# A change to a kernel

A Trainium2 kernel in raw Bass. Each change is traced through the code before it is run; then its result is given, and at the end why.

## The inputs

From the reference program:

~~~python
kernel_name = 'mk_conv_attn_hybrid_d2_conv_nhwc512_r4_dab20a'
~~~

The reference program's inputs, by name, type and shape:

~~~text
x: float32 [32, 16, 32, 128]
L0_conv_coalition: int32 [16]
L0_conv_masks: int32 [5, 16, 16]
L0_conv_agent_temporal_mask: int32 [32, 32]
L0_conv_emb_W: float32 [16, 128]
L0_conv_Wq: float32 [128, 128]
L0_conv_bq: float32 [128]
L0_conv_Wk: float32 [128, 128]
L0_conv_bk: float32 [128]
L0_conv_Wv: float32 [128, 128]
L0_conv_bv: float32 [128]
L0_conv_Wo: float32 [128, 128]
L0_conv_bo: float32 [128]
L1_attn_Wq: float32 [128, 128]
L1_attn_bq: float32 [128]
L1_attn_Wk: float32 [128, 128]
L1_attn_bk: float32 [128]
L1_attn_Wv: float32 [128, 128]
L1_attn_bv: float32 [128]
L1_ffn_router_w: float32 [128, 8]
L1_ffn_router_b: float32 [8]
L1_ffn_gate_up_proj: float32 [8, 128, 512]
L1_ffn_gate_up_proj_bias: float32 [8, 512]
L1_ffn_down_proj: float32 [8, 256, 128]
L1_ffn_down_proj_bias: float32 [8, 128]
~~~

## The kernel

This version passes the check below. Parts that the changes do not touch are left out, as marked.

~~~python
from contextlib import ExitStack
import numpy as np
import concourse.bass as bass
from concourse import mybir
F32, F16, BF16, I32 = mybir.dt.float32, mybir.dt.float16, mybir.dt.bfloat16, mybir.dt.int32
ALU = mybir.AluOpType
ACT = mybir.ActivationFunctionType
AX = mybir.AxisListType
P = 128
B, A, T, C = 32, 16, 32, 128
H, HD = 8, 16
S = 5
TILES = A * T // P
TOK = A * T
PAIRS = B // 2
# ... lines 16 to 22 stand in the diff
REGION = B * TOK + BLOCK
BLOCKS = 2 * B * TOK // BLOCK + E
TURN = 8
TURNS = BLOCKS // TURN
NOW = TURN + 2
ROW = C + 4
LN_STEPS, ROUTE_STEPS, PLACE_STEPS = 7, 22, 15
NO_SLOT = 1e6
HALF = 64
CONST = {}
def _constants():
    parts, at = {0: [], 1: []}, [0, 0]
    def put(late, name, a):
        full = np.zeros((P, a.shape[1]), np.float32)
        full[: a.shape[0]] = a
        CONST[name] = (at[late], a.shape[1])
        at[late] += a.shape[1]
        parts[late].append(full)
    r = np.arange(P)
# ... lines 42 to 47 stand in the diff
    put(1, "before", (r[:, None] < r[None, :]) * 1.0)
    put(1, "rank_of", np.tile(float(E) - np.arange(E), (P, 8)))
    put(1, "region", np.tile(np.arange(E) * float(REGION), (P, 8)))
    put(1, "block_no", np.tile(np.arange(BLOCKS) * 1.0, (P, 1)))
    tok = np.arange(B)[None, :, None] * TOK + r[:, None, None] * TILES + np.arange(TILES)[None, None, :]
    put(1, "slot1", (2.0 * tok + 1).reshape(P, -1))
    return np.concatenate(parts[0], 1), np.concatenate(parts[1], 1)
EARLY, LATE = _constants()
class Named(dict):
    def __getattr__(self, name):
        return self[name]
def const(cst, name):
    at, n = CONST[name]
    return cst[:, at:at + n]
def need(eng, sem, count):
    if isinstance(count, int) and count <= 0:
        return
    eng.wait_ge(sem, count)
def most(count, top):
    return min(count, top) if isinstance(count, int) else count
def pipelined(eng, steps, depth, unroll, work):
    def body(m, n):
        for together in work:
            running = []
            for stage, f, *args in together if isinstance(together, list) else [together]:
                if not isinstance(m, int) or 0 <= m - stage < steps:
                    running.append(f(m - stage, (n - stage) % unroll, *args) or iter(()))
            while running:
                for one in running[:2]:
                    if next(one, "end") == "end":
                        running.remove(one)
    for m in range(depth):
        body(m, m)
    with eng.Fori(0, (steps - depth) // unroll) as turn:
        for n in range(depth, depth + unroll):
            body(unroll * turn + n, n)
    for m in range(steps, steps + depth - 1):
        body(m, m)
def agent_attention(nc, cst, resid, ones16, x, coalition, masks, emb_W, Wq, bq, Wk, bk, Wv, bv, Wo, bo, consts):
    with ExitStack() as ctx:
        def sb(name, shape, dt=F32):
            return ctx.enter_context(nc.sbuf_tensor(name, shape, dt))
# ... lines 90 to 157 stand in the diff
        @block.sync
        def _(sp):
            sp.dma_start(cst[:], consts).then_inc(s.consts_in, 16)
# ... lines 161 to 167 stand in the diff
            for g, loaded in enumerate(r_in):
                part = slice(GROUP * g, GROUP * (g + 1))
                sp.dma_start(resid[:, part, :], x_tok[part].rearrange("b p c -> p b c")).then_inc(loaded, 16)
            def second_pass(m):
                for u in range(2):
                    need(sp, s.xT_psum, 2 * m + u - 1)
                    sp.dma_start(xb[:, u, :], x_tok[2 * m + u]).then_inc(x_in[u], 16)
            second_pass(0)
            with sp.Fori(1, PAIRS) as m:
                second_pass(m)
        @block.gpsimd
        def _(pool):
            g = nc.gpsimd
            g.memset(half[:], -0.5).then_inc(s.half_set, 1)
            pool.wait_ge(s.coal_in, 16)
            g.indirect_dma_start(emb16[:], None, emb_W, bass.IndirectOffsetOnAxis(ap=coal[:], axis=0)).then_inc(s.emb_in, 16)
# ... lines 184 to 308 stand in the diff
            t = nc.tensor
            def first(g):
                pe.wait_ge(r_in[g], 16)
                for b in range(GROUP * g, GROUP * (g + 1)):
                    need(pe, s.gst_done, b - 3)
                    for j in range(TILES):
                        last = t.transpose(ps[:, b % 4, j * P:(j + 1) * P], resid[:, b, j * P:(j + 1) * P], ident)
                    last.then_inc(s.gT_psum, 1)
            pe.wait_ge(s.consts_in, 16)
            first(0)
            pe.wait_ge(s.setup_v, 4)
            t.matmul(ps[:, 4, 0:S * A], mrep[:], ident[0:S * A, 0:S * A], start=True, stop=True).then_inc(s.setup_pe, 1)
# ... lines 321 to 327 stand in the diff
            pe.wait_ge(s.gst_done, B)
            for q in range(A):
                last = t.transpose(ps[0:HALF, q // 4, (q % 4) * P:(q % 4 + 1) * P], msum[:, q, :], ident)
            last.then_inc(s.setup_pe, 1)
            pe.wait_ge(s.gsum_done, 1)
            t.matmul(ps[:, 7, 0:2 * B], group, gsum[:].rearrange("p n b -> p (n b)"), start=True, stop=True).then_inc(s.gmean_psum, 1)
            pe.wait_ge(s.spread_done, 1)
            def xT(k, ring, u):
                b = 2 * k + u
                need(pe, x_in[u], 16 * k + 16)
# ... lines 338 to 441 stand in the diff
        def _(dve):
            v = nc.vector
            steps = [0]
            def step(ins):
                ins.then_inc(s.setup_v, 1)
                steps[0] += 1
                dve.wait_ge(s.setup_v, steps[0])
            dve.wait_ge(s.consts_in, 16)
            dve.wait_ge(s.masks_in, 16)
            step(v.memset(ones16[:], 1.0))
            step(v.tensor_scalar(mflt[:], mraw[:], 0.0, None, ALU.is_gt))
# ... lines 453 to 468 stand in the diff
            step(v.tensor_tensor(brow[:], ps[0:1, 6, 0:C], bo_row[:], ALU.add))
            step(v.tensor_scalar(brow[:], brow[:], WS, None, ALU.mult))
            row = brow[:].rearrange("p (o c) -> p o c", o=1).to_broadcast([1, TILES, C])
            hi, lo = (bo_hl[r:r + 1, :].rearrange("p (o c) -> p o c", o=TILES) for r in (0, 32))
            step(v.tensor_copy(hi, row))
            step(v.tensor_copy(lo, row))
            step(v.tensor_tensor(brow[:], brow[:], bo_hl[0:1, 0:C], ALU.subtract))
            step(v.tensor_copy(lo, row))
            for b in range(B):
                dve.wait_ge(s.gT_psum, b + 1)
                v.bn_stats(gst6[:, b, :], ps[:, b % 4, :]).then_inc(s.gst_done, 1)
            dve.wait_ge(s.gst_done, B)
            even, dev_even, odd, dev_odd = (gst6[:, :, n] for n in (1, 2, 4, 5))
            step(v.tensor_tensor(gtmp[:, 0, :], even, even, ALU.mult))
            step(v.tensor_tensor(gtmp[:, 1, :], odd, odd, ALU.mult))
            step(v.tensor_tensor(gtmp[:, 1, :], gtmp[:, 0, :], gtmp[:, 1, :], ALU.add))
            step(v.tensor_tensor(gtmp[:, 0, :], dev_even, dev_odd, ALU.add))
            step(v.scalar_tensor_tensor(gsum[:, 1, :], gtmp[:, 0, :], 2.0 / TOK, gtmp[:, 1, :], ALU.mult, ALU.add))
# ... lines 487 to 495 stand in the diff
            v.tensor_copy(gmean[:].rearrange("p n b -> p (n b)"), ps[:, 7, 0:2 * B]).then_inc(s.gst_done, 1)
            dve.wait_ge(s.gst_done, B + 1)
            step(v.tensor_tensor(gtmp[:, 0, :], gmean[:, 0, :], gmean[:, 0, :], ALU.mult))
            v.scalar_tensor_tensor(gtmp[:, 1, :], gmean[:, 1, :], GN_EPS, gtmp[:, 0, :], ALU.add, ALU.subtract).then_inc(s.gvar_done, 1)
            dve.wait_ge(s.rstd_done, 1)
            step(v.scalar_tensor_tensor(nmr[:], gmean[:, 0, :], -1.0, rstd[:], ALU.mult, ALU.mult))
            step(v.tensor_tensor(shift[:], embT[:].rearrange("p (o a) -> p o a", o=1).to_broadcast([P, B, A]),
                                 nmr[:].rearrange("p (b o) -> p b o", o=1).to_broadcast([P, B, A]), ALU.add))
# ... lines 504 to 542 stand in the diff
                v.reciprocal(recip[:].rearrange("p n g -> p (n g)"), bank_d).then_inc(s.recip_done, 1)
            def add(k, ring, u):
# ... lines 545 to 556 stand in the diff
    def step(ins, wait=True):
        ins.then_inc(sem, 1)
        done[0] += 1
        if wait:
            eng.wait_ge(sem, base + done[0])
    return step
def woven_chain(eng, sem, base):
    done = [0]
    def step(ins, wait=True):
        ins.then_inc(sem, 1)
        done[0] += 1
        count = base + done[0]
        yield
        if wait:
            eng.wait_ge(sem, count)
    return step
def token_mixer(nc, cst, resid, ones16, ident, late, ffn, rows_dram, Wq, bq, Wk, bk, Wv, bv, router_w, router_b,
# ... lines 574 to 576 left out
    with ExitStack() as ctx:
        def sb(name, shape, dt=F32):
            return ctx.enter_context(nc.sbuf_tensor(name, shape, dt))
# ... lines 580 to 592 left out
        half = sb("m_half", [P, 8])
# ... lines 594 to 616 left out
        ps = ctx.enter_context(nc.psum_tensor("m_ps", [P, 8, TOK], F32))
        bank_x, bank_q, banks_kv, bank_s, banks_o, bank_r = ps[:, 0], ps[:, 1], ps[:, 2:4], ps[:, 4], ps[:, 5:7], ps[:, 7]
# ... lines 619 to 626 left out
        def _(sp):
            sp.dma_start(cst[:], late).then_inc(s.late_in, 16)
            sp.dma_start(wq[:], Wq).then_inc(s.small_in, 16)
            sp.dma_start(wkv[:, 0, :], Wk).then_inc(s.small_in, 16)
            sp.dma_start(wkv[:, 1, :], Wv).then_inc(s.small_in, 16)
            sp.dma_start(wr[:], router_w).then_inc(s.small_in, 16)
            sp.dma_start(bq_col[:], bq.rearrange("(c o) -> c o", o=1)).then_inc(s.small_in, 16)
            sp.dma_start(bkv_f[:, 0, :], bk.rearrange("(o c) -> o c", o=1)).then_inc(s.small_in, 16)
            sp.dma_start(bkv_f[:, 1, :], bv.rearrange("(o c) -> o c", o=1)).then_inc(s.small_in, 16)
            sp.dma_start(rb[:], router_b.rearrange("(o e) -> o e", o=1).to_broadcast([P, E])).then_inc(s.small_in, 16)
            sp.dma_start(w1_f[:], gate_up.rearrange("e c i -> c e i")).then_inc(s.w1_in, 16)
            sp.dma_start(w2_f[:], down.rearrange("e (n i) c -> i e n c", n=2)).then_inc(s.w2_in, 16)
            sp.dma_start(b1_f[:], gate_up_bias.rearrange("(o e) i -> o (e i)", o=1)).then_inc(s.b_in, 16)
            sp.dma_start(b2_f[:], down_bias.rearrange("(o e) c -> o (e c)", o=1)).then_inc(s.b_in, 16)
            sp.wait_ge(s.set_v, 10)
            sp.dma_start(rows_dram[E * REGION:E * REGION + BLOCK].rearrange("(n p) w -> p n w", p=P), ffn["nobody"][:]).then_inc(s.nobody_in, 16)
            sp.wait_ge(s.table, 2)
            for e in range(E):
                row = sp.value_load(ffn["tail_i"][0:1, e:e + 1], min_val=e * REGION, max_val=(e + 1) * REGION - BLOCK)
                sp.dma_start(rows_dram[bass.ds(row, BLOCK)].rearrange("(n p) w -> p n w", p=P), ffn["nobody"][:]).then_inc(s.nobody_in, 16)
            sp.wait_ge(s.nobody_in, 16 * (E + 1))
        @block.gpsimd
        def _(pool):
            g = nc.gpsimd
            g.memset(half[:], -0.5).then_inc(s.set_g, 1)
# ... lines 652 to 654 left out
            def biases_low(k, ring):
# ... lines 656 to 658 left out
                g.tensor_tensor(b1_f[:], b1_f[:], b1_row[0:1, :], ALU.subtract).then_inc(s.bl_done, 1)
                g.tensor_tensor(b2_f[:], b2_f[:], b2_row[0:1, :], ALU.subtract).then_inc(s.bl_done, 1)
# ... lines 661 to 668 left out
            def send(k, ring, u):
                slot = 2 * ring + u
# ... lines 671 to 680 left out
        def _(act):
            a = nc.scalar
            act.wait_ge(s.small_in, 16 * 8)
            def weights(k, ring):
# ... lines 685 to 716 left out
            def q(k, ring, u):
                b = 2 * k + u
                need(act, s.q_psum, b + 1)
                need(act, s.qf_done, b)
                a.activation(ef[:, 0, :], bank_q, ACT.Exp, bias=bq_col[:]).then_inc(s.qe_done, 1)
                a.activation(rf[:, 0, :], bank_q, ACT.Relu, bias=bq_col[:]).then_inc(s.qe_done, 1)
# ... lines 723 to 736 left out
            def hi(k, ring, u):
                d, slot = 2 * k + u, 2 * ring + u
                need(act, s.norm2, d + 1)
                need(act, s.rows_out, 16 * 16 * (k - 1))
                dst = rows[:, slot].bitcast(F16)[:, :, 0:C]
# ... lines 742 to 750 left out
        def _(pe):
            t = nc.tensor
            pe.wait_ge(s.set_v, 13)
            def xT(k, ring, u):
# ... lines 755 to 759 left out
                for j in range(TILES):
                    last = t.transpose(bank_x[:, j * P:(j + 1) * P], xn[:, u, j * P:(j + 1) * P], ident)
                last.then_inc(s.xT, 1)
            def q(k, ring, u):
                b = 2 * k + u
                need(pe, s.xt_done, b + 1)
                need(pe, s.qe_done, 2 * b)
                t.matmul(bank_q, wq[:], xt[:, u, :], start=True, stop=True).then_inc(s.q_psum, 1)
            def k_v(k, ring, u):
# ... lines 769 to 771 left out
                for n in range(2):
                    t.matmul(banks_kv[:, n], ones16[0:64, :], bkv_hl[:].rearrange("p i c -> p (i c)"), start=True, stop=False)
                    for i in range(2):
                        j = 2 * n + i
                        last = t.matmul(banks_kv[:, n, i * 2 * C:(i + 1) * 2 * C], xt[:, u, j * P:(j + 1) * P],
                                        wkv[:].rearrange("p w c -> p (w c)"), start=False, stop=i == 1)
                last.then_inc(s.kv_psum, 1)
            def sums(k, ring, u):
# ... lines 780 to 783 left out
                for j in range(TILES):
                    last = t.matmul(bank_s[:, 0:C + 2], kf[:, u, j * P:(j + 1) * P], vo[:, u, j, :], start=j == 0, stop=j == TILES - 1)
                last.then_inc(s.s_psum, 1)
            def outs(k, ring, u):
# ... lines 788 to 791 left out
                for j in range(TILES):
                    last = t.matmul(banks_o[:, j // 2, (j % 2) * 256:(j % 2) * 256 + C + H], qf[:, u, j * P:(j + 1) * P], kv[:, u, :],
                                    start=True, stop=True)
                last.then_inc(s.o_psum, 1)
            def xT2(k, ring, u):
# ... lines 797 to 799 left out
                for j in range(TILES):
                    last = t.transpose(bank_r[:, j * P:(j + 1) * P], xn2[:, u, j * P:(j + 1) * P], ident)
                last.then_inc(s.xT2, 1)
            def logits(k, ring, u):
# ... lines 804 to 806 left out
                for j in range(TILES):
                    n = (u * TILES + j) * E
                    last = t.matmul(bank_x[:, n:n + E], xt2[:, u, j * P:(j + 1) * P], wr[:], start=True, stop=True)
# ... lines 810 to 823 left out
        def _(dve):
# ... lines 825 to 837 left out
            step(v.tensor_copy(before16[:], const(cst, "before")))
# ... lines 839 to 851 left out
            def stats(k, ring, n, sem):
# ... lines 853 to 857 left out
                for u in range(2):
                    for j in range(TILES):
                        ins = v.bn_stats(st6[:, n, u * TILES + j, :], resid[:, b + u, j * C:(j + 1) * C])
# ... lines 861 to 871 left out
            def norm(k, ring, u, n, dst, pow_done, done):
# ... lines 873 to 879 left out
                for j in range(TILES):
                    i = u * TILES + j
                    ins = v.tensor_scalar(dst[:, u, j * C:(j + 1) * C], resid[:, b, j * C:(j + 1) * C],
# ... lines 883 to 912 left out
            def lo(k, ring, u):
                d, slot = 2 * k + u, 2 * ring + u
# ... lines 915 to 918 left out
            def route(k, ring):
                step = woven_chain(dve, s.route, ROUTE_STEPS * k)
                need(dve, s.lg_psum, 2 * k + 2)
                shape = [P, 8, E]
                wide = lambda ap: ap.rearrange("p (n o) -> p n o", o=1).to_broadcast(shape)
                rank3 = rank_of.rearrange("p (n e) -> p n e", e=E)
                bias = rb[:].rearrange("p (o e) -> p o e", o=1).to_broadcast(shape)
# ... lines 926 to 939 left out
            def placed(k, ring):
                d, slot = 2 * k, 2 * ring
# ... lines 942 to 1021 left out
def experts(nc, ident, ffn, rows_dram, res_dram):
    w1_hl, b1_hl, w2_hl, b2_hl = ffn["w1_hl"], ffn["b1_hl"], ffn["w2_hl"], ffn["b2_hl"]
    with ExitStack() as ctx:
        def sb(name, shape, dt=F32):
            return ctx.enter_context(nc.sbuf_tensor(name, shape, dt))
        ident16 = sb("e_ident16", [P, P], F16)
        ones16 = sb("e_ones16", [P, BLOCK], F16)
# ... lines 1029 to 1039 left out
        ps = ctx.enter_context(nc.psum_tensor("e_ps", [P, 8, 2 * BLOCK], F32))
# ... lines 1041 to 1171 left out
            def low(k, i, j):
                need(dve, s.hh_done, k + 1)
                need(dve, s.y_psum, k - 1)
                v.tensor_tensor(hid_hl[:, i % 2, 1].rearrange("p q c -> p (q c)"), hid[:, i % 2],
                                hid_hl[:, i % 2, 0].rearrange("p q c -> p (q c)"), ALU.subtract).then_inc(s.hl_done, 1)
# ... lines 1177 to 1212 left out
def build(nc, t):
    rows_dram = nc.dram_tensor("rows", (E * REGION + BLOCK, ROW), F32, kind="Internal").ap()
    res_dram = nc.dram_tensor("results", (2 * B * TOK, C), F32, kind="Internal").ap()
    with ExitStack() as ctx:
        def sb(name, shape, dt=F32):
            return ctx.enter_context(nc.sbuf_tensor(name, shape, dt))
        early = sb("early", [P, EARLY.shape[1]])
        resid = sb("resid", [P, B, TOK])
        ones16 = sb("ones16", [P, P], F16)
# ... lines 1222 to 1233 left out
        ident = const(early, "ident")
# ... lines 1235 to 1253 left out
~~~

## The check

Each version is built for the chip and then run in the instruction-level simulator with its race detector on. The run must end, and the outputs must be finite and agree with the reference within bounds. A version can fail by a data race, a semaphore race, a deadlock, NaN or inf, wrong values, a read of memory that it has not written, or a refusal by the build. The simulator fills memory that was never written with NaN and refuses most reads of bytes that still belong to an earlier tile.

## Change 1, to the kernel above

~~~diff
--- before.py
+++ after.py
@@ -16,7 +16,6 @@
 GROUP = 4
 WS = 64.0
 GN_EPS, LN_EPS, ATT_EPS = 1e-5, 1e-5, 1e-6
-ON_DVE = 7
 TABLE_STEP = 18
 E, I = 8, 256
 BLOCK = 256
@@ -42,6 +41,8 @@
     put(0, "ident", np.eye(P))
     put(0, "block8", r[:, None] // HD == np.arange(H)[None, :])
     put(0, "group", (r[:, None] // 4 == r[None, :] // 4) / 8.0)
+    put(0, "parity", (r[:, None] // HD) % 2 == np.arange(2)[None, :])
+    put(0, "pair_of", r[:, None] // (2 * HD) == np.arange(4)[None, :])
     put(0, "eye_qk", np.tile(np.eye(A), (S, 1)))
     put(1, "block_kv", (r[:, None] // HD == r[None, :] // HD) / float(TOK))
     put(1, "block_ks", (r[:, None] // HD == np.arange(H)[None, :]) / float(TOK))
@@ -90,68 +91,54 @@
         def sem(name):
             return ctx.enter_context(nc.semaphore(name))
         x_tok = x.rearrange("b a (tl j) c -> b (a tl) (j c)", j=TILES)
-        arena = sb("arena", [P, 2 * 2 * 2 * TOK * H], F16)
-        carved = [0]
-        def carve(shape, dt=F32):
-            n = int(np.prod(shape[1:])) * 2
-            at = carved[0]
-            carved[0] += n
-            ap = arena[0:shape[0], at:at + n].bitcast(dt)
-            if len(shape) == 3:
-                ap = ap.rearrange("p (m n) -> p m n", m=shape[1])
-            return ap
         ident, group, block8 = const(cst, "ident"), const(cst, "group"), const(cst, "block8")
-        wstage = carve([P, 4, C])
-        w_f = carve([P, 4, C])
-        w_hl = sb("w_hl", [P, 2, 4, C], F16)
+        parity, pair_of = const(cst, "parity"), const(cst, "pair_of")
+        w_f = sb("w_f", [P, 4, C])
         bias0 = sb("bias0", [P, 4])
+        bq_par = sb("bq_par", [P, 2])
+        bk_pair = sb("bk_pair", [P, 4])
         bo_row = sb("bo_row", [1, C])
         brow = sb("brow", [1, C])
         bo_hl = sb("bo_hl", [64, TOK], F16)
+        inv16 = sb("inv16", [64, P], F16)
         emb16 = sb("emb16", [A, C])
         embT = sb("embT", [P, A])
         coal = sb("coal", [A, 1], I32)
         shift = sb("shift", [P, B, A])
-        gst6 = carve([P, B, 6])
-        gsum = carve([P, 2, B])
-        gmean = carve([P, 2, B])
-        gtmp = carve([P, 2, B])
-        half = carve([P, B])
+        gst6 = sb("gst6", [P, B, 6])
+        gsum = sb("gsum", [P, 2, B])
+        gmean = sb("gmean", [P, 2, B])
+        gtmp = sb("gtmp", [P, 2, B])
+        half = sb("half", [P, B])
         rstd = sb("rstd", [P, B])
-        nmr = carve([P, B])
-        mraw = carve([S * A, A], I32)
-        mflt = carve([S * A, A])
-        mrep = carve([S * A, H, A])
-        mkq = carve([P, S, A])
+        nmr = sb("nmr", [P, B])
+        mraw = sb("mraw", [S * A, A], I32)
+        mflt = sb("mflt", [S * A, A])
+        mrep = sb("mrep", [S * A, H, A])
+        mkq = sb("mkq", [P, S, A])
         msum = sb("msum", [P, A, HALF])
-        mspread = sb("mspread", [P, A // 2, P], BF16)
-        bd = arena[:].rearrange("p (n u l g h q) -> p n u l g h q", n=2, u=2, l=2, h=H, q=A)
-        bdq, bdp = bd[:, 0], bd[:, 1]
+        mspread = sb("mspread", [P, A // 2, P])
         xb = sb("xb", [P, 2, TOK])
         xi = sb("xi", [P, 2, TOK])
-        xhl = sb("xhl", [P, 2, 2, TOK], F16)
-        t32 = sb("t32", [P, 4, TOK])
-        qhl = sb("qhl", [P, 2, 2, TOK], F16)
-        khl = sb("khl", [P, 2, 2, TOK], F16)
-        vhl = sb("vhl", [P, 6, 2, TOK], F16)
+        qm = sb("qm", [P, 2, T, 2, A])
+        km = sb("km", [P, 2, T, 4, A])
+        v32 = sb("v32", [P, 6, TOK])
+        vm = sb("vm", [P, 2, TILES * H, 4, HD])
         sm = sb("sm", [P, 2, TOK])
         rmax = sb("rmax", [P, 2, T])
         pt = sb("pt", [P, 2, TOK])
-        phl = sb("phl", [P, 2, 2, TOK], F16)
+        pm = sb("pm", [P, 2, TILES * H, 2, A])
         recip = sb("recip", [P, A // 2, 2 * TILES * H])
-        rparts = sb("rparts", [P, 3, A // 2, 2 * TILES * H], BF16)
         o32 = sb("o32", [P, 2, TOK])
-        othl = sb("othl", [P, 2, 2, TOK], F16)
+        ot32 = sb("ot32", [P, 2, TOK])
         ps = ctx.enter_context(nc.psum_tensor("ps", [P, 8, TOK], F32))
         bank_xy, bank_q, bank_k, bank_vo, bank_s, bank_t, bank_d = (ps[:, n, :] for n in range(7))
         s = Named({n: sem(n) for n in """
             consts_in weights_in masks_in coal_in emb_in r0_in r1_in r2_in r3_in r4_in r5_in r6_in r7_in x0_in x1_in
             setup_v spread_done half_set setup_pe gT_psum gst_done gvar_done gsum_done gmean_psum rstd_done
-            xT_psum xi_done xh_done xl_done q_psum k_psum v_psum q32_done qh_done ql_done k32_done kh_done
-            kl_done v32_done vh_done vl_done bdq_done s_psum rmax_done sm_done e_done et_psum et_done d_psum
-            recip_done rh_done rest_done rm_done rl_done bdq_rest_done bdp_rest_done w_psum p_done ph_done pl_done
-            bdp_done o_psum o32_done ot_psum ot32_done oth_done
-            otl_done y_psum x1_done out_done""".split()})
+            xT_psum xi_done q_psum k_psum v_psum q0_done q1_done km_done v32_done vm_done
+            s_psum rmax_done sm_done e_done et_psum et_done d_psum recip_done w_psum pm_done
+            o_psum o32_done ot_psum ot32_done y_psum x1_done""".split()})
         x_in = [s.x0_in, s.x1_in]
         r_in = [s.r0_in, s.r1_in, s.r2_in, s.r3_in, s.r4_in, s.r5_in, s.r6_in, s.r7_in]
         block = ctx.enter_context(nc.Block())
@@ -161,7 +148,7 @@
             sp.dma_start(coal[:], coalition.rearrange("(a o) -> a o", o=1)).then_inc(s.coal_in, 16)
             sp.dma_start(mraw[:], masks.rearrange("s q k -> (s q) k")).then_inc(s.masks_in, 16)
             for n, w in enumerate((Wq, Wk, Wv, Wo)):
-                sp.dma_start(wstage[:, n, :], w).then_inc(s.weights_in, 16)
+                sp.dma_start(w_f[:, n, :], w).then_inc(s.weights_in, 16)
             for n, v in enumerate((bq, bk, bv)):
                 sp.dma_start(bias0[:, n:n + 1], v.rearrange("(c o) -> c o", o=1)).then_inc(s.weights_in, 16)
             sp.dma_start(bo_row[:], bo.rearrange("(o c) -> o c", o=1)).then_inc(s.weights_in, 16)
@@ -184,125 +171,63 @@
             pool.wait_ge(s.half_set, 1)
             pool.wait_ge(s.gvar_done, 1)
             g.tensor_tensor(rstd[:], gtmp[:, 1, :], half[:], ALU.pow).then_inc(s.rstd_done, 1)
-            def low(dst, full, high, full_done, high_done, done, n, free, freed):
-                need(pool, full_done, n + 1)
-                need(pool, high_done, n + 1)
-                need(pool, free, freed)
-                g.tensor_tensor(dst, full, high, ALU.subtract).then_inc(done, 1)
-            def recip_rest(k, ring):
-                need(pool, s.rh_done, k + 1)
-                g.tensor_tensor(recip[:], recip[:], rparts[:, 0], ALU.subtract).then_inc(s.rest_done, 1)
-            def recip_low(k, ring):
-                need(pool, s.rm_done, k + 1)
-                g.tensor_tensor(rparts[:, 2], recip[:], rparts[:, 1], ALU.subtract).then_inc(s.rl_done, 1)
-            def xl(k, ring, u):
-                b = 2 * k + u
-                low(xhl[:, u, 1, :], xi[:, u, :], xhl[:, u, 0, :], s.xi_done, s.xh_done, s.xl_done, b, s.v_psum, b - 1)
-            def pl(k, ring, u):
-                d = 2 * k + u
-                need(pool, s.bdp_rest_done, d - 1)
-                low(phl[:, u, 1, :], pt[:, u, :], phl[:, u, 0, :], s.p_done, s.ph_done, s.pl_done, d, s.bdp_done, d - 1)
-            def ql_kl(k, ring, u):
-                b = 2 * k + u
-                need(pool, s.bdq_rest_done, b - 1)
-                low(qhl[:, u, 1, :], t32[:, 0, :], qhl[:, u, 0, :], s.q32_done, s.qh_done, s.ql_done, b, s.bdq_done, b - 1)
-                low(khl[:, u, 1, :], t32[:, 1, :], khl[:, u, 0, :], s.k32_done, s.kh_done, s.kl_done, b, s.s_psum, b - 1)
-            def vl(k, ring, u):
-                b, slot = 2 * k + u, 2 * ring + u
-                low(vhl[:, slot, 1, :], t32[:, 2, :], vhl[:, slot, 0, :], s.v32_done, s.vh_done, s.vl_done, b, s.o_psum, b - 5)
-            def otl(k, ring, u):
-                e = 2 * k + u
-                low(othl[:, u, 1, :], t32[:, 3, :], othl[:, u, 0, :], s.ot32_done, s.oth_done, s.otl_done, e, s.y_psum, e - 1)
-            pipelined(pool, PAIRS, 4, 3, [
-                (0, xl, 0), (2, pl, 0), (0, xl, 1), (2, pl, 1), (0, ql_kl, 0), (3, otl, 0), (3, otl, 1), (0, vl, 0),
-                (0, ql_kl, 1), (1, recip_rest), (1, recip_low), (0, vl, 1),
-            ])
+            def values(k, ring, u):
+                e, slot = 2 * k + u, 2 * ring + u
+                need(pool, s.v32_done, e + 1)
+                need(pool, s.o_psum, e - 1)
+                full = v32[:, slot, :].rearrange("p (n d) -> p n d", d=HD)
+                mask = pair_of[:, 0:1].rearrange("p (n d) -> p n d", d=1).to_broadcast([P, TILES * H, HD])
+                g.tensor_tensor(vm[:, u, :, 0, :], full, mask, ALU.mult)
+                for n in range(1, 4):
+                    ins = g.tensor_scalar(vm[:, u, :, n, :], full, pair_of[:, n:n + 1], None, ALU.mult)
+                ins.then_inc(s.vm_done, 1)
+            pipelined(pool, PAIRS, 4, 3, [(2, values, 0), (2, values, 1)])
         @block.scalar
         def _(act):
             a = nc.scalar
-            def xh(k, ring, u):
-                b = 2 * k + u
-                need(act, s.xi_done, b + 1)
-                need(act, s.v_psum, b - 1)
-                need(act, s.xl_done, b - 1)
-                a.activation(xhl[:, u, 0, :], xi[:, u, :], ACT.Copy).then_inc(s.xh_done, 1)
-            def spread_rest(dst, src, done):
-                for n in range(ON_DVE, H):
-                    ins = a.activation(dst[:, :, :, n, :], src.rearrange("p l (g q) -> p l g q", q=A), ACT.Copy, scale=block8[:, n:n + 1])
-                ins.then_inc(done, 1)
-            def spread_q(k, ring, u):
-                need(act, s.qh_done, 2 * k + u + 1)
-                need(act, s.ql_done, 2 * k + u + 1)
-                need(act, s.s_psum, 2 * k + u - 1)
-                spread_rest(bdq[:, u], qhl[:, u], s.bdq_rest_done)
-            def spread_p(k, ring, u):
-                need(act, s.ph_done, 2 * k + u + 1)
-                need(act, s.pl_done, 2 * k + u + 1)
-                need(act, s.o_psum, 2 * k + u - 1)
-                spread_rest(bdp[:, u], phl[:, u], s.bdp_rest_done)
-            def recip_high(k, ring):
-                need(act, s.recip_done, k + 1)
-                a.activation(rparts[:, 0], recip[:], ACT.Copy).then_inc(s.rh_done, 1)
-            def recip_middle(k, ring):
-                need(act, s.rest_done, k + 1)
-                a.activation(rparts[:, 1], recip[:], ACT.Copy).then_inc(s.rm_done, 1)
             def exp(k, ring, u):
                 c = 2 * k + u
                 need(act, s.sm_done, c + 1)
                 a.activation(sm[:, u, :], sm[:, u, :], ACT.Exp, scale=HD ** -0.5).then_inc(s.e_done, 1)
-            def ph(k, ring, u):
-                d = 2 * k + u
-                need(act, s.p_done, d + 1)
-                need(act, s.bdp_done, d - 1)
-                need(act, s.pl_done, d - 1)
-                need(act, s.bdp_rest_done, d - 1)
-                a.activation(phl[:, u, 0, :], pt[:, u, :], ACT.Copy).then_inc(s.ph_done, 1)
+            def et(k, ring, u):
+                c = 2 * k + u
+                need(act, s.et_psum, c + 1)
+                need(act, s.pm_done, c - 1)
+                a.activation(pt[:, u, :], bank_t, ACT.Copy).then_inc(s.et_done, 1)
+            def q(k, ring, u):
+                b = 2 * k + u
+                need(act, s.q_psum, b + 1)
+                need(act, s.s_psum, b - 1)
+                a.activation(qm[:, u, :, 1, :], bank_q.rearrange("p (t a) -> p t a", a=A), ACT.Identity,
+                             bias=bq_par[:, 1:2], scale=parity[:, 1:2]).then_inc(s.q1_done, 1)
+            def keys(k, ring, u):
+                b = 2 * k + u
+                need(act, s.k_psum, b + 1)
+                need(act, s.s_psum, b - 1)
+                for n in range(4):
+                    ins = a.activation(km[:, u, :, n, :], bank_k.rearrange("p (t a) -> p t a", a=A), ACT.Identity,
+                                       bias=bk_pair[:, n:n + 1], scale=pair_of[:, n:n + 1])
+                ins.then_inc(s.km_done, 1)
+            def v(k, ring, u):
+                b, slot = 2 * k + u, 2 * ring + u
+                need(act, s.v_psum, b + 1)
+                need(act, s.vm_done, b - 5)
+                a.activation(v32[:, slot, :], bank_vo, ACT.Copy).then_inc(s.v32_done, 1)
             def o(k, ring, u):
                 e = 2 * k + u
                 need(act, s.o_psum, e + 1)
                 need(act, s.ot_psum, e - 1)
-                a.activation(o32[:, u, :], bank_vo, ACT.Copy, scale=1.0 / S).then_inc(s.o32_done, 1)
-            def et(k, ring, u):
-                c = 2 * k + u
-                need(act, s.et_psum, c + 1)
-                need(act, s.ph_done, c - 1)
-                need(act, s.pl_done, c - 1)
-                a.activation(pt[:, u, :], bank_t, ACT.Copy).then_inc(s.et_done, 1)
-            def project(bank, n, bias, psum, low_done, full_done, dst, high_done, b, free, freed):
-                need(act, psum, b + 1)
-                need(act, low_done, b)
-                need(act, free, freed)
-                if bias is None:
-                    a.activation(t32[:, n, :], bank, ACT.Copy, scale=1.0 / WS).then_inc(full_done, 1)
-                    a.activation(dst, bank, ACT.Copy, scale=1.0 / WS).then_inc(high_done, 1)
-                else:
-                    a.activation(t32[:, n, :], bank, ACT.Identity, bias=bias, scale=1.0 / WS).then_inc(full_done, 1)
-                    a.activation(dst, bank, ACT.Identity, bias=bias, scale=1.0 / WS).then_inc(high_done, 1)
-            def q_k(k, ring, u):
-                b = 2 * k + u
-                need(act, s.bdq_rest_done, b - 1)
-                project(bank_q, 0, bias0[:, 0:1], s.q_psum, s.ql_done, s.q32_done, qhl[:, u, 0, :], s.qh_done, b,
-                        s.bdq_done, b - 1)
-                project(bank_k, 1, bias0[:, 1:2], s.k_psum, s.kl_done, s.k32_done, khl[:, u, 0, :], s.kh_done, b,
-                        s.s_psum, b - 1)
-            def v(k, ring, u):
-                b, slot = 2 * k + u, 2 * ring + u
-                project(bank_vo, 2, None, s.v_psum, s.vl_done, s.v32_done, vhl[:, slot, 0, :], s.vh_done, b,
-                        s.o_psum, b - 5)
+                a.activation(o32[:, u, :].rearrange("p (n h d) -> p h n d", n=4, h=H), bank_vo.rearrange("p (h n d) -> p h n d", n=4, h=H),
+                             ACT.Copy, scale=1.0 / S).then_inc(s.o32_done, 1)
             def ot(k, ring, u):
                 e = 2 * k + u
                 need(act, s.ot_psum, e + 1)
-                need(act, s.otl_done, e)
                 need(act, s.y_psum, e - 1)
-                src = bank_t.rearrange("p (t j q) -> p j q t", j=TILES, q=A)
-                a.activation(t32[:, 3, :].rearrange("p (j q t) -> p j q t", j=TILES, q=A), src, ACT.Copy).then_inc(s.ot32_done, 1)
-                a.activation(othl[:, u, 0, :].rearrange("p (j q t) -> p j q t", j=TILES, q=A), src, ACT.Copy).then_inc(s.oth_done, 1)
-            act.wait_ge(s.weights_in, 16 * 8)
+                a.activation(ot32[:, u, :], bank_t, ACT.Copy).then_inc(s.ot32_done, 1)
+            act.wait_ge(s.setup_v, TABLE_STEP)
             pipelined(act, PAIRS, 4, 3, [
-                (1, exp, 0), (3, o, 0), (0, xh, 0), (2, ph, 0), (0, xh, 1), (2, ph, 1), (1, et, 0), (1, exp, 1),
-                (0, q_k, 0), (1, et, 1), (2, spread_p, 0), (3, o, 1), (3, ot, 0), (0, spread_q, 0), (3, ot, 1),
-                (0, v, 0), (0, q_k, 1), (0, v, 1), (1, recip_high), (1, recip_middle), (0, spread_q, 1),
-                (2, spread_p, 1),
+                (1, exp, 0), (3, o, 0), (1, et, 0), (1, exp, 1), (0, q, 0), (0, keys, 0), (3, o, 1), (1, et, 1),
+                (0, v, 0), (3, ot, 0), (0, q, 1), (3, ot, 1), (0, keys, 1), (0, v, 1),
             ])
         @block.tensor
         def _(pe):
@@ -321,7 +246,7 @@
             pe.wait_ge(s.emb_in, 16)
             t.transpose(ps[:, 5, 0:A], emb16[:], ident[0:A, 0:A]).then_inc(s.setup_pe, 1)
             pe.wait_ge(s.weights_in, 16 * 8)
-            t.matmul(ps[0:1, 6, 0:C], bias0[:, 2:3], wstage[:, 3, :], start=True, stop=True).then_inc(s.setup_pe, 1)
+            t.matmul(ps[0:1, 6, 0:C], bias0[:, 2:3], w_f[:, 3, :], start=True, stop=True).then_inc(s.setup_pe, 1)
             for g in range(1, B // GROUP):
                 first(g)
             pe.wait_ge(s.setup_v, TABLE_STEP)
@@ -338,104 +263,101 @@
                 need(pe, s.xi_done, b)
                 need(pe, s.x1_done, b - 6 - u)
                 for j in range(TILES):
-                    last = t.transpose(bank_xy.rearrange("p (n j) -> p j n", j=TILES)[:, j, :], xb[:, u, j * P:(j + 1) * P], ident)
+                    at = bank_xy[:, j * P:(j + 1) * P].rearrange("p (g a) -> p a g", a=A)
+                    last = t.transpose(at, xb[:, u, j * P:(j + 1) * P], ident)
                 last.then_inc(s.xT_psum, 1)
-            def products(out, lhs, rhs, start=True, stop=True):
-                t.matmul(out, lhs[0], rhs[0], start=start, stop=False)
-                t.matmul(out, lhs[0], rhs[1], start=False, stop=False)
-                return t.matmul(out, lhs[1], rhs[0], start=False, stop=stop)
             def qk(k, ring, u):
                 c = 2 * k + u
-                need(pe, s.bdq_done, c + 1)
-                need(pe, s.bdq_rest_done, c + 1)
-                need(pe, s.kl_done, c + 1)
+                need(pe, s.q0_done, c + 1)
+                need(pe, s.q1_done, c + 1)
+                need(pe, s.km_done, c + 1)
                 need(pe, s.sm_done, c)
-                for n in range(T):
-                    last = products(bank_s[:, n * A:(n + 1) * A], [bdq[:, u, l, n] for l in range(2)],
-                                    [khl[:, u, l, n * A:(n + 1) * A] for l in range(2)])
+                for n in range(T // TILES):
+                    for j in range(TILES):
+                        at = j * (T // TILES) + n
+                        last = t.matmul(bank_s[32 * j:32 * j + 32, n * 64:(n + 1) * 64], qm[:, u, at].rearrange("p r a -> p (r a)"),
+                                        km[:, u, at].rearrange("p n a -> p (n a)"), start=True, stop=True)
                 last.then_inc(s.s_psum, 1)
             def q_k(k, ring, u):
                 b = 2 * k + u
-                need(pe, s.xl_done, b + 1)
-                x2 = [xhl[:, u, l, :] for l in range(2)]
-                need(pe, s.qh_done, b)
-                products(bank_q, [w_hl[:, l, 0, :] for l in range(2)], x2).then_inc(s.q_psum, 1)
-                need(pe, s.kh_done, b)
-                products(bank_k, [w_hl[:, l, 1, :] for l in range(2)], x2).then_inc(s.k_psum, 1)
+                need(pe, s.xi_done, b + 1)
+                need(pe, s.q0_done, b)
+                need(pe, s.q1_done, b)
+                t.matmul(bank_q, w_f[:, 0, :], xi[:, u, :], start=True, stop=True).then_inc(s.q_psum, 1)
+                need(pe, s.km_done, b)
+                t.matmul(bank_k, w_f[:, 1, :], xi[:, u, :], start=True, stop=True).then_inc(s.k_psum, 1)
             def v(k, ring, u):
                 b = 2 * k + u
-                need(pe, s.vh_done, b)
+                need(pe, s.xi_done, b + 1)
+                need(pe, s.v32_done, b)
                 need(pe, s.o32_done, 2 * k - 4)
                 for j in range(TILES):
-                    last = products(bank_vo[:, j * P:(j + 1) * P], [xhl[:, u, l, j * P:(j + 1) * P] for l in range(2)],
-                                    [w_hl[:, l, 2, :] for l in range(2)])
+                    last = t.matmul(bank_vo[:, j * P:(j + 1) * P], xi[:, u, j * P:(j + 1) * P], w_f[:, 2, :], start=True, stop=True)
                 last.then_inc(s.v_psum, 1)
             def et(k, ring, u):
                 c = 2 * k + u
                 need(pe, s.e_done, c + 1)
                 need(pe, s.et_done, c)
                 if u == 0:
-                    need(pe, s.oth_done, c - 4)
-                for j in range(TILES):
-                    last = t.transpose(bank_t[:, j * P:(j + 1) * P], sm[:, u, j * P:(j + 1) * P], ident)
+                    need(pe, s.ot32_done, c - 4)
+                for n in range(4):
+                    last = t.transpose(bank_t[:, n * P:(n + 1) * P], sm[:, u, n * P:(n + 1) * P], ident)
                 last.then_inc(s.et_psum, 1)
             def sums(k, ring):
                 need(pe, s.et_done, 2 * k + 2)
-                need(pe, s.p_done, 2 * k)
+                need(pe, s.pm_done, 2 * k)
                 e4 = pt[:].rearrange("p u (g q) -> p q u g", q=A)
-                for q in range(A):
-                    lo = HALF * (q % 2)
-                    dst = bank_d[lo:lo + HALF, (q // 2) * 64:(q // 2 + 1) * 64]
-                    last = t.matmul(dst, msum[:, q, :], e4[:, q], start=True, stop=True)
+                for n in range(A // 2):
+                    for r in range(2):
+                        q, lo = r * A // 2 + n, HALF * r
+                        last = t.matmul(bank_d[lo:lo + HALF, n * 64:(n + 1) * 64], msum[:, q, :], e4[:, q], start=True, stop=True)
                 last.then_inc(s.d_psum, 1)
             def weights(k, ring):
-                need(pe, s.rl_done, k + 1)
-                need(pe, s.p_done, 2 * k)
-                for q in range(A):
-                    lo = HALF * (q % 2)
-                    for part in range(3):
-                        last = t.matmul(ps[:, 6 + q % 2, (q // 2) * 64:(q // 2 + 1) * 64], mspread[lo:lo + S * 8, q // 2, :],
-                                        rparts[lo:lo + S * 8, part, q // 2, :], start=part == 0, stop=part == 2)
+                need(pe, s.recip_done, k + 1)
+                need(pe, s.pm_done, 2 * k)
+                for n in range(A // 2):
+                    for r in range(2):
+                        lo = HALF * r
+                        last = t.matmul(ps[:, 6 + r, n * 64:(n + 1) * 64], mspread[lo:lo + S * 8, n, :],
+                                        recip[lo:lo + S * 8, n, :], start=True, stop=True)
                 last.then_inc(s.w_psum, 1)
             def pv(k, ring, u):
-                e, slot = 2 * k + u, 2 * ring + u
-                need(pe, s.bdp_done, e + 1)
-                need(pe, s.bdp_rest_done, e + 1)
+                e = 2 * k + u
+                need(pe, s.pm_done, e + 1)
+                need(pe, s.vm_done, e + 1)
                 if u:
                     need(pe, s.o32_done, e)
                 else:
-                    need(pe, s.vh_done, most(e + 6, B))
-                    need(pe, s.vl_done, e + 2)
-                for j in range(TILES):
-                    for h in range(H):
-                        n = j * H + h
-                        last = products(bank_vo[:, n * HD:(n + 1) * HD], [bdp[:, u, l, n] for l in range(2)],
-                                        [vhl[:, slot, l, n * HD:(n + 1) * HD] for l in range(2)])
+                    need(pe, s.v32_done, most(e + 6, B))
+                for h in range(H):
+                    for j in range(TILES):
+                        n = (h // 2) * 8 + j * 2 + h % 2
+                        last = t.matmul(bank_vo[32 * j:32 * j + 32, h * 64:(h + 1) * 64], pm[:, u, n].rearrange("p r a -> p (r a)"),
+                                        vm[:, u, j * H + h].rearrange("p n d -> p (n d)"), start=True, stop=True)
                 last.then_inc(s.o_psum, 1)
             def ot(k, ring, u):
                 e = 2 * k + u
                 need(pe, s.o32_done, e + 1)
-                need(pe, s.oth_done, e)
+                need(pe, s.ot32_done, e)
                 if u == 0:
                     need(pe, s.et_done, most(e + 6, B))
-                for j in range(TILES):
-                    last = t.transpose(bank_t[:, j * P:(j + 1) * P], o32[:, u, j * P:(j + 1) * P], ident)
+                for n in range(4):
+                    at = bank_t.rearrange("p (j a n r) -> p n j r a", j=TILES, n=4, r=2)[:, n]
+                    last = t.transpose(at, o32[:, u, n * P:(n + 1) * P], ident)
                 last.then_inc(s.ot_psum, 1)
             def y(k, ring, u):
                 e = 2 * k + u
-                need(pe, s.otl_done, e + 1)
+                need(pe, s.ot32_done, e + 1)
                 need(pe, s.x1_done, e)
                 if u == 0:
                     need(pe, s.xi_done, most(e + 8, B))
-                t.matmul(bank_xy, ones16[0:64, :], bo_hl[:], start=True, stop=False)
+                t.matmul(bank_xy, inv16[:], bo_hl[:], start=True, stop=False)
                 for j in range(TILES):
-                    o = bank_xy[:, j * P:(j + 1) * P]
-                    last = products(o, [othl[:, u, l, j * P:(j + 1) * P] for l in range(2)],
-                                    [w_hl[:, l, 3, :] for l in range(2)], start=False, stop=j == TILES - 1)
+                    last = t.matmul(bank_xy[:, j * P:(j + 1) * P], ot32[:, u, j * P:(j + 1) * P], w_f[:, 3, :], start=False, stop=j == TILES - 1)
                 last.then_inc(s.y_psum, 1)
             pipelined(pe, PAIRS, 4, 3, [
-                (1, qk, 0), (3, pv, 0), (0, xT, 0), (2, weights), (0, xT, 1), (1, qk, 1), (1, et, 0), (0, q_k, 0),
-                (1, et, 1), (3, pv, 1), (3, ot, 0), (1, sums), (0, v, 0), (3, ot, 1), (0, q_k, 1), (3, y, 0),
+                (1, qk, 0), (3, pv, 0), (0, xT, 0), (2, weights), (1, qk, 1), (0, xT, 1), (1, et, 0), (0, q_k, 0),
+                (1, et, 1), (3, pv, 1), (3, ot, 0), (1, sums), (0, v, 0), (0, q_k, 1), (3, ot, 1), (3, y, 0),
                 (0, v, 1), (3, y, 1),
             ])
         @block.vector
@@ -453,16 +375,17 @@
             step(v.tensor_tensor(mflt[:], mflt[:], const(cst, "eye_qk")[0:S * A, :], ALU.max))
             step(v.tensor_copy(mrep[:], mflt[:].rearrange("p (o k) -> p o k", o=1).to_broadcast([S * A, H, A])))
             step(v.memset(bo_hl[:], 0.0))
+            step(v.memset(inv16[:], 1.0 / WS))
             dve.wait_ge(s.weights_in, 16 * 8)
-            step(v.tensor_scalar(w_f[:], wstage[:], WS, None, ALU.mult))
-            step(v.tensor_copy(w_hl[:, 0], w_f[:]))
-            step(v.tensor_tensor(w_hl[:, 1], w_f[:], w_hl[:, 0], ALU.subtract))
+            step(v.tensor_scalar(bq_par[:], parity, bias0[:, 0:1], None, ALU.mult))
+            step(v.tensor_scalar(bk_pair[:], pair_of, bias0[:, 1:2], None, ALU.mult))
             dve.wait_ge(s.setup_pe, 1)
             step(v.tensor_copy(mkq[:].rearrange("p s q -> p (s q)"), ps[:, 4, 0:S * A]))
             for n in range(8):
                 step(v.tensor_scalar(msum[:, :, n * S:(n + 1) * S], mkq[:].rearrange("p s q -> p q s"),
                                      block8[:, n:n + 1], None, ALU.mult))
             step(v.tensor_copy(msum[:, :, 8 * S:HALF], msum[:, :, 0:HALF - 8 * S]))
+            assert steps[0] == TABLE_STEP
             dve.wait_ge(s.setup_pe, 2)
             step(v.tensor_copy(embT[:], ps[:, 5, 0:A]))
             dve.wait_ge(s.setup_pe, 3)
@@ -487,9 +410,8 @@
             v.tensor_tensor(gsum[:, 0, :], even, odd, ALU.add).then_inc(s.gsum_done, 1)
             dve.wait_ge(s.setup_pe, 4)
             for q4 in range(4):
-                src = ps[0:HALF, q4, :].rearrange("p (n r c) -> p n r c", n=2, r=2)
-                for r in range(2):
-                    ins = v.tensor_copy(mspread[HALF * r:HALF * (r + 1), 2 * q4:2 * q4 + 2, :], src[:, :, r, :])
+                lo, n = HALF * (q4 // 2), 4 * (q4 % 2)
+                ins = v.tensor_copy(mspread[lo:lo + HALF, n:n + 4, :], ps[0:HALF, q4, :].rearrange("p (n c) -> p n c", n=4))
             ins.then_inc(s.spread_done, 1)
             dve.wait_ge(s.spread_done, 1)
             dve.wait_ge(s.gmean_psum, 1)
@@ -504,39 +426,33 @@
             def xi_(k, ring, u):
                 b = 2 * k + u
                 need(dve, s.xT_psum, b + 1)
-                need(dve, s.xl_done, b - 1)
-                need(dve, s.xh_done, b - 1)
-                v.scalar_tensor_tensor(xi[:, u, :].rearrange("p (t a) -> p t a", a=A), bank_xy.rearrange("p (a t) -> p t a", a=A),
+                need(dve, s.v_psum, b - 1)
+                v.scalar_tensor_tensor(xi[:, u, :].rearrange("p (t a) -> p t a", a=A), bank_xy.rearrange("p (t a) -> p t a", a=A),
                                        rstd[:, bass.ds(b, 1)],
                                        shift[:, bass.ds(b, 1), :].to_broadcast([P, T, A]), ALU.mult, ALU.add).then_inc(s.xi_done, 1)
+            def q(k, ring, u):
+                b = 2 * k + u
+                need(dve, s.q_psum, b + 1)
+                need(dve, s.s_psum, b - 1)
+                v.tensor_scalar(qm[:, u, :, 0, :], bank_q.rearrange("p (t a) -> p t a", a=A), parity[:, 0:1], bq_par[:, 0:1],
+                                ALU.mult, ALU.add).then_inc(s.q0_done, 1)
             def shifted(k, ring, u):
                 c = 2 * k + u
                 need(dve, s.s_psum, c + 1)
-                s3 = bank_s.rearrange("p (t k) -> p t k", k=A)
-                v.tensor_reduce(rmax[:, u, :], s3, AX.X, ALU.max).then_inc(s.rmax_done, 1)
+                s3 = bank_s.rearrange("p (g n k) -> p g n k", n=4, k=A)
+                v.tensor_reduce(rmax[:, u, :], bank_s.rearrange("p (t k) -> p t k", k=A), AX.X, ALU.max).then_inc(s.rmax_done, 1)
                 need(dve, s.rmax_done, c + 1)
                 need(dve, s.et_psum, c - 1)
-                v.tensor_tensor(sm[:, u, :].rearrange("p (t k) -> p t k", k=A), s3,
-                                rmax[:, u, :].rearrange("p (t o) -> p t o", o=1).to_broadcast([P, T, A]), ALU.subtract).then_inc(s.sm_done, 1)
+                v.tensor_tensor(sm[:, u, :].rearrange("p (n g k) -> p g n k", n=4, k=A), s3,
+                                rmax[:, u, :].rearrange("p (g n o) -> p g n o", n=4, o=1).to_broadcast([P, T // 4, 4, A]), ALU.subtract).then_inc(s.sm_done, 1)
             def p(k, ring, u):
                 need(dve, s.w_psum, k + 1)
-                w = ps[:, 6:8, :].rearrange("p r (n u g) -> p u g n r", n=A // 2, u=2)[:, u]
-                e4 = pt[:, u, :].rearrange("p (g n r) -> p g n r", n=A // 2, r=2)
-                v.tensor_tensor(e4, e4, w, ALU.mult).then_inc(s.p_done, 1)
-            def spread(dst, src, done):
-                for n in range(ON_DVE):
-                    ins = v.tensor_scalar(dst[:, :, :, n, :], src.rearrange("p l (g q) -> p l g q", q=A), block8[:, n:n + 1], None, ALU.mult)
-                ins.then_inc(done, 1)
-            def spread_q(k, ring, u):
-                need(dve, s.qh_done, 2 * k + u + 1)
-                need(dve, s.ql_done, 2 * k + u + 1)
-                need(dve, s.s_psum, 2 * k + u - 1)
-                spread(bdq[:, u], qhl[:, u], s.bdq_done)
-            def spread_p(k, ring, u):
-                need(dve, s.ph_done, 2 * k + u + 1)
-                need(dve, s.pl_done, 2 * k + u + 1)
                 need(dve, s.o_psum, 2 * k + u - 1)
-                spread(bdp[:, u], phl[:, u], s.bdp_done)
+                w = ps[:, 6:8, :].rearrange("p r (n u g) -> p u g (r n)", n=A // 2, u=2)[:, u]
+                e3 = pt[:, u, :].rearrange("p (g q) -> p g q", q=A)
+                for r in range(2):
+                    ins = v.scalar_tensor_tensor(pm[:, u, :, r, :], e3, parity[:, r:r + 1], w, ALU.mult, ALU.mult)
+                ins.then_inc(s.pm_done, 1)
             def reciprocals(k, ring):
                 need(dve, s.d_psum, k + 1)
                 need(dve, s.w_psum, k)
@@ -545,12 +461,12 @@
                 e = 2 * k + u
                 need(dve, s.y_psum, e + 1)
                 r = resid[:, e, :]
-                v.scalar_tensor_tensor(r, bank_xy, 1.0 / WS, r, ALU.mult, ALU.add).then_inc(s.x1_done, 1)
+                v.tensor_tensor(r, bank_xy, r, ALU.add).then_inc(s.x1_done, 1)
             for loaded in r_in:
                 dve.wait_ge(loaded, 16)
             pipelined(dve, PAIRS, 4, 3, [
-                (0, xi_, 0), (1, shifted, 0), (2, p, 0), (2, p, 1), (0, xi_, 1), (1, shifted, 1), (2, spread_p, 0),
-                (0, spread_q, 0), (1, reciprocals), (3, add, 0), (2, spread_p, 1), (3, add, 1), (0, spread_q, 1),
+                (1, shifted, 0), (0, xi_, 0), (2, p, 0), (1, shifted, 1), (0, xi_, 1), (2, p, 1), (0, q, 0),
+                (1, reciprocals), (0, q, 1), (3, add, 0), (3, add, 1),
             ])
 def chain(eng, sem, base):
     done = [0]
~~~

### Trace

1. The hunks in order.
   - Constants: `ON_DVE` goes; `parity` [128,2] and `pair_of` [128,4] arrive.
   - Buffers: the arena, the f16 high/low pairs and about 25 semaphores go. `qm`, `km`, `v32`, `vm`, `pm`, `ot32`, `inv16`, `bq_par` and `bk_pair` come.
   - SP: weights land in `w_f`.
   - Pool: only `values` stands in the `pipelined` list.
   - ACT: `q`, `keys`, `v`, `et`, `o`, `ot`, `exp`.
   - PE: scores and PV become 32 matmuls each, writing 32-partition output strips; every product is fp32.
   - DVE: set-up steps, `mspread` layout, `q`, permuted `sm`, masked `p`, plain `add`.

2. Set-up count. The steps are ones16 1, is_gt 2, max 3, mrep 4, bo_hl 5, inv16 6, bq_par 7, bk_pair 8, mkq 9, eight msum 17, msum copy 18. `TABLE_STEP` is 18, so the assert holds. PE's wait for 4 still covers mrep. ACT waits for 18 before it reads `bq_par` or `bk_pair`, and PE waits for 18 before `inv16`. Pool reads `pair_of` only after `v32_done`, which follows the constants.

3. Space in bytes per partition. The arena alone held 65,536, and the removed split buffers held tens of thousands more. The new large ones are qm 8,192, km 16,384, vm 16,384, v32 12,288, pm 8,192 and ot32 4,096, which is 65,536 in all. With `resid` and the others, the visible total is about 173,000, well below 208 KiB.

4. Token order. `xT` writes source partition (a,g) of chunk j at column j*128+g*16+a. `xi_` reads `(t a)` with t=j*8+g, and the shift depends on a only. This agrees.

5. Scores. With at=j*8+n, the left side is q masked by head parity (32 columns) and the right side is k masked by head pair (64 columns). Output partition is 32j+16r+query, and column is 64g+16*pair+key. Each entry is head 2*pair+r. For j=3, n=7, at is 31, partitions are 96..127 and columns 448..511. No two outputs overlap, so `start=True` loses nothing.

6. Softmax layout. `sm` is written as (pair, g, k), so the transpose of block n puts (g,k) on partitions and n*128+j*32+r*16+q on columns. `sums` takes q=r*8+n into `bank_d` rows 64r, columns 64n. `mspread` uses q4: q4=0 gives lo 0, n 0; q4=1 gives lo 0, n 4; q4=2 gives lo 64, n 0; q4=3 gives lo 64, n 4. That matches q=8r+n. All 128 rows of `bank_d` are written before `reciprocal`.

7. Can `(r n)` be one dimension in `p`? The stride of r is one bank, 512 elements; n is 8 steps of 64, also 512. It merges to stride 64, count 16. The instruction has one PSUM tensor input (`w`), `e3` in SBUF and a parity pointer, which is legal.

8. PV. pm index (h//2)*8+j*2+h%2 picks head h. `pm` is masked by g parity and `vm` by g pair, so partition 32j+16r+q and column 64h+16n+d hold g=2n+r. `o` reorders to (n h d). `ot` writes j*128+a*8+2n+r, the (a tl) row order of `resid`. For n=3, r=1, a=15, j=3 the column is 511. The output has three free dimensions, which fits a 4-D pattern.

9. Scaling. The bias is multiplied by 64 into `bo_hl` and by 1/64 in `inv16`, exact in f16. The weights are no longer scaled, and `add` no longer divides. The q bias is masked with the same parity as its scale; the v bias goes through `brow`. Consistent.

10. Buffer reuse, at trip m.
    - `v32`: slots repeat after six, and `vm_done >= b-5` covers b-6.
    - `vm`: `o_psum >= e-1` covers e-2.
    - `pm`: the same wait.
    - `qm` and `km`: `s_psum >= b-1`.
    - `xi`: `v_psum >= b-1`, and v follows q_k on PE, whose matmuls complete in program order.
    - `pt`: `pm_done >= c-1`, which lies after `w_psum` and so after `sums`.
    - `recip`: `w_psum >= k`.

11. Shared banks. `pv` with u=0 waits `v32_done` 2m, and `v` waits `o32_done` 2m-4; these are exactly the last readers of bank 3. In bank 5, `et` waits `ot32_done` 2m-6 and `ot` waits `et_done` 2m. In bank 0, `xT` waits `x1_done` 2m-6 and `y` waits `xi_done` 2m+2. `most` caps the tail at 32. In bank 6, `sums` waits `pm_done` 2k and `weights` waits `recip_done` k+1.

12. Deadlock, middle trip. DVE `p` 0 needs pv 0, which needs only last trip's work. ACT `et` 0 needs `p` 0, and PE `et` 1 needs ACT `et` 0 and `exp` 1. pv 1 follows, then DVE `p` 1 and ACT `o` 1, `et` 1. PE `sums`, v 0 and q_k 1 need those and DVE `q` 0. ACT `ot` 0 comes after v 0. PE ot 1, y 0, v 1 and y 1 follow with `add` 0. No cycle appears. At m=4 every register count is positive; `ot32_done` c-4 is 2. The tail trips 16 to 18 only drop stages.

13. Two readers of one bank. DVE `q` waits `q_psum, b + 1` and reads `bank_q`; ACT `q` waits the same and reads the same bank. Nothing orders them, and at b=0 both start on the same increment. Their writes go to disjoint halves of `qm`, and PE waits for both before overwriting. So no byte is read and written unordered. However, the Trainium skill's PSUM page says two engines on one bank and quadrant collide, reads against reads included. On silicon this is a real hazard. Whether the simulator's detector counts two reads as a bank conflict is not visible in the printed lines, so this stays open.

14. Correction to step 10's scope: `values` has its increment only on the last of four Pool writes. Each Q7 core serves its own 16 partitions of every instruction in turn, so the last completion covers the earlier ones. The masks are read-only and no core reads another's output.

15. Weighing. Layouts, counts, reuse waits and progress all close. The riskiest new access is the pair of `bank_q` reads; PE's `need(pe, s.q0_done, b)` and `need(pe, s.q1_done, b)` close it against the writer, and only read against read remains. If the detector treats that as a conflict, B would come first, on the first trip. The forecast is a pass, with that reservation.

Verdict before the run: it passes the check (chance of passing: 66 in 100).

### Result

The version failed with a data race.

~~~text
PsumBankConflict: PSUM bank conflict (core 0): Activation READ(ps) and the earlier DVE READ(ps) both use PSUM bank 1, partitions 0-31, and nothing orders them: the earlier instruction is DVE instruction #75 and engine Activation is only synchronized with DVE instructions through #73.
Prior Instruction I-2857 : DVE TensorScalarPtr wait:S[q_psum]>=1 out=[dt.float32@qm_set:[[2048, 128], [32, 32], [1, 16]]] in=[dt.float32@ps_set+512:[[4096, 128], [1, 512]], dt.float32@early_set+264:[[286, 128], [1, 1]], dt.float32@bq_par_set:[[2, 128], [1, 1]]] op0=AluOpType.mult reverse0=False op1=AluOpType.add reverse1=False apply_transpose=False is_tensor_scalar_addr=False is_scalar_tensor_tensor=False is_tensor_tensor_scan=False negate_second_output=False  update:S[q0_done]++1
Current Instruction I-233 : ACT Activation wait:S[q_psum]>=1 out=[dt.float32@qm_set+16:[[2048, 128], [32, 32], [1, 16]]] in=[dt.float32@ps_set+512:[[4096, 128], [1, 512]], dt.float32@bq_par_set+1:[[2, 128], [1, 1]], dt.float32@early_set+265:[[286, 128], [1, 1]], 0] func=ActivationFunctionType.Identity  update:S[q1_done]++1
~~~

## Trying a fix

Step 13 found it: DVE `TensorScalarPtr` I-2857 (#75) and `Activation` I-233 both wait `q_psum>=1` and read PSUM bank 1, while Activation is synchronized with DVE only through #73. ACT `q` must wait for `q0_done`; DVE waiting instead would delay its later stages. No other bank shows this slip.

~~~diff
--- before.py
+++ after.py
@@ -198,4 +198,5 @@
                 b = 2 * k + u
                 need(act, s.q_psum, b + 1)
+                need(act, s.q0_done, b + 1)
                 need(act, s.s_psum, b - 1)
                 a.activation(qm[:, u, :, 1, :], bank_q.rearrange("p (t a) -> p t a", a=A), ACT.Identity,
~~~

`q0_done` at b+1 puts each ACT read after the DVE read of that b, and PE's `q1_done` wait guards the next write. The new risk is a cycle: DVE `q` 0 follows `p` 1, which needs pv 1, but that needs only ACT `o` 0, `et` 0 and `exp` 1, all issued before ACT `q` 0. DVE `q` 1 needs ACT `o` 1 and `et` 1, also earlier than ACT `q` 1. A later hidden fault remains the main doubt. Chance of passing: 86 in 100.

The patched version passed the check.

The run confirms that the added wait removes the reported conflict and that nothing it hid fails the check; the patched version was not run on a chip. The patch cures the fault: `need(act, s.q0_done, b + 1)` puts each ACT read of `bank_q` after the DVE read for the same b. ACT's queue is in order, so its stages after `q` now also come after DVE's read. The split of `qm` between the engines stays.

## Why change 1 failed

The deciding rule is in the Trainium skill's PSUM page and in the message: two engines may not access one bank and quadrant at once, reads against reads included. Before the change both reads of `bank_q` stood in ACT's `project`, so one engine's queue kept them apart. A chip would be harmed too wherever the reads overlap (not run): the page reports `PSUM_COLLISION`, status 1004 and mostly wrong data in colliding reads.

The trace in hindsight. Step 13 found the exact pair, said "Nothing orders them", and cited the page's warning about reads against reads. It then left the matter open because "Whether the simulator's detector counts two reads as a bank conflict is not visible in the printed lines". Leaving it open was the mistake: the page's rule makes no exception for reads, and the run counts the pair as a data race.

Step 15 said rightly that `need(pe, s.q0_done, b)` and `need(pe, s.q1_done, b)` order the readers only against the writer, and that read against read remains. Its mistake was to forecast a pass over that unordered pair, which is reached on the first trip. The patched version adds only the missing order between the readers and passes, so the layouts of steps 4 to 8 and the reuse waits of steps 10 and 11 needed no edit.

Step 1 overstated one point, which does not touch the failure: "every product is fp32" leaves out the bias product in `y`, `t.matmul(bank_xy, inv16[:], bo_hl[:], start=True, stop=False)`, whose operands are both F16.

To carry over. When a change splits the evacuation of one PSUM bank between ScalarE and VectorE and both touch the same 32-partition quadrant, look for a semaphore path from one reader to the other. A shared wait on the producer and disjoint destinations do not supply one, and two reads collide as well.
